# A change to a kernel

A Trainium2 kernel in Tile for eight cores. Each change is traced through the code before it is run; then its result is given, and at the end why.

## The inputs

From the reference program:

~~~python
kernel_name = 'mk_metaformer_d1_conv_nhwc128_9d13c5'
~~~

The reference program's inputs, by name, type and shape, before any split over the cores:

~~~text
x: bfloat16 [4, 256, 128, 128]
L0_conv_wq: bfloat16 [256, 256]
L0_conv_wk: bfloat16 [256, 256]
L0_conv_wv: bfloat16 [256, 256]
L0_conv_wo: bfloat16 [256, 256]
L0_conv_rq: bfloat16 [16, 16, 128, 128]
L0_conv_rk: bfloat16 [16, 16, 128, 128]
L0_conv_rv: bfloat16 [16, 16, 128, 128]
L0_conv_Gq: bfloat16 [16, 1, 1, 1]
L0_conv_Gk: bfloat16 [16, 1, 1, 1]
L0_conv_Gv1: bfloat16 [16, 1, 1, 1]
L0_conv_Gv2: bfloat16 [16, 1, 1, 1]
L0_ffn_gate_w: bfloat16 [64, 128]
L0_ffn_gate_b: bfloat16 [64]
L0_ffn_weight1: bfloat16 [64, 129, 512]
L0_ffn_weight2: bfloat16 [64, 513, 128]
~~~

## The kernel

This version passes the check below.

~~~python
import concourse.bass as bass
from concourse import mybir
from concourse.masks import make_identity
dt = mybir.dt
AF = mybir.ActivationFunctionType
ALU = mybir.AluOpType
AX = mybir.AxisListType
GROUPS = [list(range(8))]
CORES = ("core_a", "core_b", "hbm")
def input_shard_spec():
    return {
        "x": (None, None, CORES, None),
        "L0_conv_rq": (None, CORES, None, None),
        "L0_conv_rk": (None, CORES, None, None),
        "L0_conv_rv": (None, CORES, None, None),
        "L0_conv_Gq": (CORES, None, None, None),
        "L0_conv_Gk": (CORES, None, None, None),
        "L0_ffn_weight1": (CORES, None, None),
        "L0_ffn_weight2": (CORES, None, None),
    }
def kernel(tc, ins, outs):
    nc = tc.nc
    f32, bf16 = dt.float32, dt.bfloat16
    x = ins["x"]
    out = outs[0]
    ACT, DVE, POOL, PE, SP = nc.scalar, nc.vector, nc.gpsimd, nc.tensor, nc.sync
    QK = 2 * 32 * 1024
    VV = 128 * 384
    SLOT = QK + VV
    snd = [nc.dram_tensor(f"snd{n}", [8, SLOT], bf16) for n in range(8)]
    rcv = [nc.dram_tensor(f"rcv{n}", [8, SLOT], bf16) for n in range(8)]
    abd = [nc.dram_tensor(f"abd{k}", [4, 8, 32, 512], bf16) for k in range(8)]
    crd = [nc.dram_tensor(f"crd{n}", [8, 128, 20], f32) for n in range(4)]
    ord_ = [nc.dram_tensor(f"ord{n}", [8, 8, 128], f32) for n in range(4)]
    def coll(stream, out_ap, in_ap, rearrange=None, repeat=None, ns=15000, sizes=None):
        with tc.collective(replica_groups=GROUPS, shared_outs=[out_ap], sems=1, stream=stream) as cc:
            (recv,) = cc.sems
            inc = cc.remote_dma_broadcast_einops(out_ap, in_ap, remote_sem=recv, rearrange=rearrange, repeat=repeat, sizes=sizes)
            cc.wait_inc(recv, inc, acquire=[out_ap], expected_ns=ns)
    from contextlib import ExitStack
    top = ExitStack()
    cst = top.enter_context(tc.sbuf_pool(name="cst", bufs=1))
    ident = cst.tile([128, 128], bf16, name="ident")
    make_identity(nc, ident[:])
    ACT.preload_act_table_set("natural_log_exp_and_others")
    main = ExitStack()
    big = main.enter_context(tc.sbuf_pool(name="big", bufs=1))
    wk = main.enter_context(tc.sbuf_pool(name="wk", bufs=1))
    ps = main.enter_context(tc.psum_pool(name="ps", bufs=1))
    def WK(tag, bufs, shape, dtype):
        return wk.tile(shape, dtype, tag=tag, bufs=bufs, name=tag)
    def SM(shape, dtype, name):
        return wk.tile(shape, dtype, tag="sm_" + name, bufs=1 if name == "st" else 2, name=name)
    def MISC(shape, dtype, name):
        return ps.tile(shape, dtype, tag="misc", bufs=2, name=name)
    def ACC(name):
        return ps.tile([128, 512], f32, tag="acc", bufs=2, name=name)
    def XT(u, eng=None):
        n, gb = u // 2, u % 2
        xt = WK("xt", 2, [128, 2, 8, 128], bf16)
        (eng or ACT).dma_start(xt[:], x[n, :, :, :].rearrange("(k p) g j -> p k g j", p=128)[:, :, 8 * gb:8 * gb + 8, :])
        return xt
    xts = {0: XT(0, SP)}
    wT = {}
    for nm in ("wq", "wk", "wv", "wo"):
        raw = WK("qs", 2, [128, 2, 256], bf16)
        SP.dma_start(raw[:], ins["L0_conv_" + nm][:, :].rearrange("(m p) c -> p m c", p=128))
        wt = cst.tile([128, 2, 256], bf16, name=nm + "T")
        for kh in range(2):
            pt = MISC([128, 2, 128], bf16, "pt")
            for m in range(2):
                PE.transpose(pt[:, m, :], raw[:, m, kh * 128:(kh + 1) * 128], ident[:])
            if nm in ("wq", "wk"):
                for m in range(2):
                    DVE.tensor_copy(wt[:, kh, m * 128:(m + 1) * 128].rearrange("p (h d c) -> p h d c", h=2, d=4),
                                    pt[:, m, :].rearrange("p (d h c) -> p h d c", d=4, h=2))
            else:
                DVE.tensor_copy(wt[:, kh, :], pt[:].rearrange("p a b -> p (a b)"))
        wT[nm] = wt
    gv1 = cst.tile([128, 16], f32, name="gv1")
    gv1b = cst.tile([128, 16], bf16, name="gv1b")
    SP.dma_start(gv1b[:], ins["L0_conv_Gv1"][:, :, :, :].rearrange("a b c d -> (a b c d)").partition_broadcast(128))
    DVE.tensor_copy(gv1[:], gv1b[:])
    vs = big.tile([128, 8, 8, 48], bf16, name="vs")
    POOL.memset(vs[:, :, :, 16:32], 0.0)
    def ln_params(st, rows, eps, neg):
        m2 = SM([128, rows], f32, f"m2{rows}")
        df = SM([128, rows], f32, f"df{rows}")
        var = SM([128, rows], f32, f"var{rows}")
        rs = SM([128, rows], f32, f"rs{rows}")
        DVE.tensor_tensor(m2[:], st[:, :, 1], st[:, :, 4], ALU.add)
        DVE.tensor_tensor(df[:], st[:, :, 1], st[:, :, 4], ALU.subtract)
        DVE.tensor_tensor(var[:], st[:, :, 2], st[:, :, 5], ALU.add)
        DVE.tensor_tensor(df[:], df[:], df[:], ALU.mult)
        DVE.tensor_scalar(df[:], df[:], 0.25, eps, op0=ALU.mult, op1=ALU.add)
        DVE.scalar_tensor_tensor(var[:], var[:], 1.0 / 128, df[:], op0=ALU.mult, op1=ALU.add)
        ACT.activation(rs[:], var[:], AF.Ln)
        ACT.activation(rs[:], rs[:], AF.Exp, scale=-0.5)
        if neg:
            DVE.scalar_tensor_tensor(m2[:], m2[:], -0.5, rs[:], op0=ALU.mult, op1=ALU.mult)
        else:
            DVE.tensor_scalar(m2[:], m2[:], 0.5, None, op0=ALU.mult)
        return m2, rs
    PS = {}
    def pre_stats(u, part):
        v3 = xts[u][:].rearrange("p k g j -> p (k g) j")
        if part == 0:
            PS[u] = dict(st=SM([128, 16, 6], f32, "st16"))
        st = PS[u]["st"]
        for r in range(8 * part, 8 * part + 8):
            DVE.bn_stats(st[:, r, :], v3[:, r, :])
        if part == 1:
            PS[u]["mr"] = ln_params(st, 16, 1e-6, False)
    def pre_apply(u, part):
        v3 = xts[u][:].rearrange("p k g j -> p (k g) j")
        mean, rs = PS[u]["mr"]
        for r in range(8 * part, 8 * part + 8):
            DVE.tensor_scalar(v3[:, r, :], v3[:, r, :], mean[:, r:r + 1], rs[:, r:r + 1], op0=ALU.subtract, op1=ALU.mult)
    def pre_conv(u, idx):
        m, qk, ck = idx // 4, idx // 2 % 2, idx % 2
        xt = xts[u]
        if ck == 0:
            PS[u]["qs"] = WK("qs", 2, [128, 4, 8, 32], bf16)
        qs = PS[u]["qs"]
        wt = wT["wq" if qk == 0 else "wk"]
        pq = MISC([128, 4, 4, 32], f32, "pq")
        for kh in range(2):
            PE.matmul(pq[:].rearrange("p a b c -> p (a b c)"), wt[:, kh, m * 128:(m + 1) * 128],
                      xt[:, kh, 4 * ck:4 * ck + 4, :].rearrange("p a b -> p (a b)"), start=kh == 0, stop=kh == 1)
        ACT.activation(qs[:, :, 4 * ck:4 * ck + 4, :], pq[:].rearrange("p g a b -> p a g b"), AF.Copy)
        if ck == 1:
            for h in range(2):
                o = h * 32768 + qk * 16384
                d = snd[u][4 * m:4 * m + 4, o:o + 16384].rearrange("d (c f) -> d c f", c=16)
                POOL.dma_start(d, qs[64 * h:64 * h + 64, :, :, :].rearrange("p a b c -> p (a b c)"))
    def pre_v(u, g2):
        xt = xts[u]
        pv = MISC([128, 2, 256], f32, "pv")
        for gg in range(2):
            for kh in range(2):
                PE.matmul(pv[:, gg, :], xt[:, kh, 2 * g2 + gg, :], wT["wv"][:, kh, :], start=kh == 0, stop=kh == 1)
        for gg in range(2):
            o = vs[:, :, 2 * g2 + gg, :].rearrange("w d (h c) -> w d h c", c=16)[:, :, 0:3:2, :]
            i0 = pv[:, gg, :].rearrange("w (d h c) -> w d h c", d=8, h=2)
            i1 = gv1[:].rearrange("w (d h) -> w d h", h=2).unsqueeze(3).to_broadcast([128, 8, 2, 16])
            DVE.tensor_tensor(o, i0, i1, ALU.mult)
    def pre_send(u):
        POOL.dma_start(snd[u][:, QK:].rearrange("d (w f) -> w d f", w=128), vs[:].rearrange("w d g c -> w d (g c)"))
        coll("qkv", rcv[u][:, :].flatten(), snd[u][:, :].flatten(), rearrange="R (S c) -> S (R c)")
    def pre_ln(u):
        for part in range(2):
            pre_stats(u, part)
        for part in range(2):
            pre_apply(u, part)
    def pre_all(u):
        pre_ln(u)
        for i in range(8):
            pre_conv(u, i)
        for i in range(4):
            pre_v(u, i)
        pre_send(u)
    pre_all(0)
    xts[1] = XT(1, SP)
    gsc_b = cst.tile([128, 2], bf16, name="gsc_b")
    gsc = cst.tile([128, 2], f32, name="gsc")
    for blk in range(8):
        g = ins["L0_conv_Gq"] if blk % 2 == 0 else ins["L0_conv_Gk"]
        ACT.dma_start(gsc_b[16 * blk:16 * blk + 16, :], g[:, :, :, :].rearrange("a b c d -> (a b c d)").partition_broadcast(16))
    DVE.tensor_copy(gsc[:], gsc_b[:])
    Tb = []
    for k in range(2):
        t1 = big.tile([128, 4, 4, 8, 32], bf16, tag=f"T1_{k}", bufs=1, name=f"T1_{k}")
        t2 = big.tile([128, 2, 2, 4, 8, 32], bf16, tag=f"T2_{k}", bufs=1, name=f"T2_{k}")
        POOL.memset(t1[:], 0.0)
        POOL.memset(t2[:], 0.0)
        Tb.append((t1, t2))
    Rh = [big.tile([128, 2, 32, 128], bf16, tag=f"R{h}", bufs=1, name=f"R{h}") for h in range(2)]
    for h in range(2):
        for rt in range(2):
            for jin in range(2):
                for qk in range(2):
                    src = ins["L0_conv_rq"] if qk == 0 else ins["L0_conv_rk"]
                    p0 = 64 * rt + 32 * jin + 16 * qk
                    v = src[:, h, :, :].rearrange("c (jp jn g) w -> c jp jn (g w)", jp=2, jn=2)
                    (SP if rt else ACT).dma_start(
                        Rh[h][p0:p0 + 16, :, :, :].rearrange("p a b c -> p a (b c)"), v[:, :, jin, :]
                    )
    for h in range(2):
        DVE.tensor_scalar(Rh[h][:], Rh[h][:], gsc[:, h:h + 1], None, op0=ALU.mult)
    pre_all(1)
    xts[2] = XT(2, SP)
    pre_ln(2)
    gv2b = cst.tile([128, 1], bf16, name="gv2b")
    gv2 = cst.tile([128, 1], f32, name="gv2")
    ACT.dma_start(gv2b[:], ins["L0_conv_Gv2"][:, 0, 0, :].unsqueeze(1).to_broadcast([16, 8, 1]))
    DVE.tensor_copy(gv2[:], gv2b[:])
    rvT = big.tile([128, 128, 48], bf16, name="rvT")
    POOL.memset(rvT[:, :, 16:32], 0.0)
    def rv_setup(h):
        rvr = WK("xt", 2, [128, 16, 128], bf16)
        ACT.dma_start(
            rvr[:].rearrange("p a b -> p (a b)"),
            ins["L0_conv_rv"][:, h, :, :].rearrange("c (jh jl) w -> c jh (jl w)", jh=8),
        )
        DVE.tensor_scalar(rvr[:], rvr[:], gv2[:], None, op0=ALU.mult)
        for jq in range(4):
            pt = MISC([128, 4, 128], bf16, "pt")
            for a in range(4):
                PE.transpose(pt[:, a, :], rvr[:, jq * 4 + a, :], ident[:])
            o = rvT[:].rearrange("w (jh jl) c -> w jl jh c", jl=16)
            for a in range(4):
                DVE.tensor_copy(
                    o[:, jq * 4 + a, :, 32 * h:32 * h + 16],
                    pt[:, a, :].rearrange("w (c jh) -> w jh c", jh=8),
                )
    gwT = cst.tile([128, 64], bf16, name="gwT")
    gwr = cst.tile([64, 128], bf16, name="gwr")
    SP.dma_start(gwr[:], ins["L0_ffn_gate_w"][:, :])
    ptg = MISC([128, 64], bf16, "pt")
    PE.transpose(ptg[:], gwr[:], ident[0:64, 0:64])
    DVE.tensor_copy(gwT[:], ptg[:])
    gbb = cst.tile([128, 1], bf16, name="gbb")
    gb_ = cst.tile([128, 1], f32, name="gb_")
    for m in range(2):
        SP.dma_start(gbb[64 * m:64 * m + 64, :], ins["L0_ffn_gate_b"][:].unsqueeze(1))
    DVE.tensor_copy(gb_[:], gbb[:])
    pm16 = cst.tile([128, 1], f32, name="pm16")
    POOL.memset(pm16[0:64, :], 0.0)
    POOL.memset(pm16[64:128, :], 16.0)
    vts, K1s, Es, ABs, lgs = {}, {}, {}, {}, {}
    def load_v(u):
        vt = big.tile([128, 8, 8, 48], bf16, tag="vt", bufs=1, name="vt")
        SP.dma_start(vt[:].rearrange("w s g c -> w s (g c)"), rcv[u][:, QK:].rearrange("s (w f) -> w s f", w=128))
        vts[u] = vt
    def loads(k):
        u, h = k // 2, k % 2
        rq = rcv[u][:, h * 32768:(h + 1) * 32768]
        T1, T2 = Tb[k % 2]
        K1 = big.tile([128, 8, 128], bf16, tag="K1", bufs=2, name="K1")
        K1r = WK("K1r", 1, [128, 4, 8, 32], bf16)
        SP.dma_start(K1r[:].rearrange("p a b c -> p (a b c)"), rq[:, 16384:].rearrange("s (c f) -> s c f", c=16))
        K1s[k] = (K1, K1r)
        for i in range(8):
            SP.dma_start(
                T1[16 * i:16 * i + 16, i % 4, :, :, :].rearrange("p a b c -> p (a b c)"),
                rq[i, 0:16384].rearrange("(c f) -> c f", c=16))
        rt2 = rq.rearrange("i (q f) -> q i f", q=32)
        for rt in range(2):
            for jin in range(2):
                p0 = 64 * rt + 32 * jin
                for jp in range(2):
                    f0 = (2 * jp + jin) * 256
                    SP.dma_start(
                        T2[p0:p0 + 32, jp, jin, :, :, :].rearrange("p i g j -> p i (g j)"),
                        rt2[:, 4 * rt:4 * rt + 4, f0:f0 + 256],
                    )
    def k1copy(k):
        K1, K1r = K1s[k]
        DVE.tensor_copy(K1[:].rearrange("p g (a b) -> p a g b", a=4), K1r[:])
    nbs = {}
    def scores(k, jgb):
        h = k % 2
        T1, T2 = Tb[k % 2]
        K1 = K1s[k][0]
        if jgb == 0:
            Es[k] = big.tile([128, 8, 2, 16, 32], bf16, tag="E", bufs=3, name="E")
            nbs[k] = SM([128, 1], f32, "nb")
        E, nb = Es[k], nbs[k]
        sc = ps.tile([128, 2, 512], f32, tag="sc", bufs=2, name="sc")
        for g in range(8):
            for rt in range(2):
                r0 = 64 * rt
                PE.matmul(
                    sc[:, rt, :].rearrange("w (a b i g) -> w a b i g", a=4, b=4, i=4)[:, :, :, :, g],
                    K1[r0:r0 + 64, g, :],
                    T1[r0:r0 + 64, :, :, g, 4 * jgb:4 * jgb + 4].rearrange("p i a b -> p a b i"),
                    start=g == 0, stop=False, skip_group_check=True,
                )
        for jp in range(2):
            for jg in range(4):
                for rt in range(2):
                    r0 = 64 * rt
                    PE.matmul(
                        sc[:, rt, :].rearrange("w (a b i) -> w a b i", a=4, b=4)[:, 2 * jp:2 * jp + 2, jg, :],
                        Rh[h][r0:r0 + 64, jp, 4 * jgb + jg, :],
                        T2[r0:r0 + 64, jp, :, :, :, 4 * jgb + jg].rearrange("p a i g -> p a (i g)"),
                        start=False, stop=jp == 1 and jg == 3, skip_group_check=True,
                    )
        if jgb == 0:
            mx = SM([128, 1], f32, "mx")
            DVE.tensor_reduce(mx[:], sc[:].rearrange("w a b -> w (a b)"), axis=AX.X, op=ALU.max)
            DVE.tensor_scalar(nb[:], mx[:], -1.0 / 16, 12.0, op0=ALU.mult, op1=ALU.add)
        ACT.activation(E[:, jgb, :, :, :].rearrange("w a b c -> w (a b c)"), sc[:].rearrange("w a b -> w (a b)"),
                       AF.Exp, bias=nb[:], scale=1.0 / 16)
    rzs = {}
    def zsum(k):
        E = Es[k]
        rz = SM([128, 2, 32], f32, "rz")
        rzb = SM([128, 2, 32], bf16, "rzb")
        for rt in range(2):
            pz = ACC("pz")
            for jgb in range(8):
                PE.matmul(pz[:], ident[:], E[:, jgb, rt, :, :].rearrange("w a b -> w (a b)"), start=jgb == 0, stop=jgb == 7)
            DVE.tensor_reduce(rz[:, rt, :], pz[:].rearrange("w (a i) -> w i a", a=16), axis=AX.X, op=ALU.add)
        DVE.reciprocal(rz[:], rz[:])
        DVE.tensor_copy(rzb[:], rz[:])
        rzs[k] = rzb
    def norm(k, rt):
        E = Es[k]
        DVE.tensor_tensor(E[:, :, rt, :, :], E[:, :, rt, :, :],
                          rzs[k][:, rt, :].unsqueeze(1).unsqueeze(1).to_broadcast([128, 8, 16, 32]), ALU.mult)
    def ab_tile(u, q):
        vt = vts[u]
        E2 = (Es[2 * u], Es[2 * u + 1])
        if q == 0:
            ABs[u] = WK("ab", 1, [128, 8, 512], bf16)
        AB = ABs[u]
        if q < 4:
            ic = q
            pa = ACC("pa")
            for h in range(2):
                for il in range(2):
                    i = 2 * ic + il
                    ev = E2[h][:, :, i // 4, :, :].rearrange("w jb (a b) ig -> w a jb b ig", a=4)
                    for g2 in range(2):
                        for t in range(4):
                            g8 = 4 * g2 + t
                            PE.matmul(
                                pa[32 * t:32 * t + 32, il * 256 + g2 * 128: il * 256 + (g2 + 1) * 128].rearrange("p (a b c) -> p a b c", a=4, b=8),
                                vt[:, i, g8, 16 * h:16 * h + 32],
                                ev[:, :, :, :, (i % 4) * 8 + g8],
                                start=h == 0 and il == 0 and g2 == 0, stop=h == 1, skip_group_check=True,
                                tile_position=(0, 32 * t),
                            )
            ABC(AB[:, 2 * ic:2 * ic + 2, 0:256], pa[:].rearrange("p (a b) -> p a b", a=2))
        else:
            jc = q - 4
            pb = ACC("pb")
            for h in range(2):
                for jl in range(8):
                    jg = 8 * jc + jl
                    for jq in range(4):
                        PE.matmul(
                            pb[32 * jq:32 * jq + 32, jl * 64:(jl + 1) * 64].rearrange("p (r i) -> p r i", r=2),
                            rvT[:, 32 * jq + jg, 16 * h:16 * h + 32],
                            E2[h][:, jg // 4, :, 4 * jq + jg % 4, :],
                            start=h == 0 and jl == 0, stop=h == 1, skip_group_check=True,
                            tile_position=(0, 32 * jq),
                        )
            ABC(AB[:, :, 256:512].rearrange("p i (j g) -> p i j g", g=8)[:, :, 8 * jc:8 * jc + 8, :],
                pb[:].rearrange("p (j i g) -> p i j g", j=8, i=8))
        if q == 7:
            coll("ab", abd[u][:, :, :, :], AB[:], rearrange="R (t c) S F -> S t R c F", ns=12000, sizes={"t": 4})
    abc_n = [0]
    def ABC(o, i):
        abc_n[0] += 1
        if abc_n[0] % 2:
            ACT.activation(o, i, AF.Copy)
        else:
            DVE.tensor_copy(o, i)
    txq = []
    outq = []
    def tx_piece(n, gb, m, gh, tb):
        tr = WK("tr", 2, [128, 8, 4, 128], bf16)
        coll("t", tr[:], tb[:, 4 * gh:4 * gh + 4, :], repeat="R p g j -> S p R g j")
        ov = out[n, m * 128:(m + 1) * 128, :, :].rearrange("p (r q) j -> p r q j", r=8)[:, :, 8 * gb + 4 * gh:8 * gb + 4 * gh + 4, :]
        outq.append((ov, tr))
    def tx():
        if txq:
            tx_piece(*txq.pop(0))
        if len(outq) > 1 or (outq and not txq):
            ov, tr = outq.pop(0)
            SP.dma_start(ov, tr[:])
    P = {}
    def ldx(u, m):
        n, gb = u // 2, u % 2
        xr = WK("xr", 1, [128, 8, 128], bf16)
        ACT.dma_start(xr[:], x[n, m * 128:(m + 1) * 128, 8 * gb:8 * gb + 8, :])
        P[u]["xr"] = xr
    def post_load(u):
        n, gb = u // 2, u % 2
        if gb == 0:
            lgs[n] = big.tile([128, 2048], f32, tag="lg", bufs=1, name="lg")
        P[u] = {}
        ldx(u, 0)
        ABr = WK("ab", 1, [128, 2, 4, 512], bf16)
        for k in range(2):
            ACT.dma_start(ABr[:, k, :, :], abd[u][:, 4 * k:4 * k + 4, :, :].rearrange("t s c f -> (s c) t f"))
        P[u]["ab"] = ABr
    def wo(u, m, gh):
        p = P[u]
        if gh == 0:
            p[m] = WK("tb", 2, [128, 8, 128], bf16)
        xr, ABr, tb = p["xr"], p["ab"], p[m]
        pw = MISC([128, 4, 128], f32, "pw")
        PE.matmul(pw[:].rearrange("p a b -> p (a b)"), ident[:], xr[:, 4 * gh:4 * gh + 4, :].rearrange("p a b -> p (a b)"),
                  start=True, stop=False)
        for k in range(2):
            PE.matmul(pw[:], wT["wo"][:, k, m * 128:(m + 1) * 128], ABr[:, k, :, gh * 128:(gh + 1) * 128], start=False, stop=False)
        for k in range(2):
            PE.matmul(
                pw[:].rearrange("p g (q j) -> p g q j", q=4), wT["wo"][:, k, m * 128:(m + 1) * 128],
                ABr[:, k, :, 256:512].rearrange("p q (j g) -> p g q j", g=8)[:, 4 * gh:4 * gh + 4, :, :],
                start=False, stop=k == 1)
        ACT.activation(tb[:, 4 * gh:4 * gh + 4, :], pw[:], AF.Copy)
        if gh == 1 and m == 0:
            ldx(u, 1)
        txq.append((u // 2, u % 2, m, gh, tb))
    def pstats(u, m):
        st = SM([128, 8, 6], f32, "st8")
        for r in range(8):
            DVE.bn_stats(st[:, r, :], P[u][m][:, r, :])
        P[u][("mr", m)] = ln_params(st, 8, 1e-5, True)
    def papply(u, m):
        nm, rs = P[u][("mr", m)]
        ln = WK("ln", 2, [128, 8, 128], bf16)
        for r in range(8):
            ACT.activation(ln[:, r, :], P[u][m][:, r, :], AF.Identity, scale=rs[:, r:r + 1], bias=nm[:, r:r + 1])
        P[u][("ln", m)] = ln
    def gate(u, m, gq):
        ln = P[u][("ln", m)]
        lT = WK("lT", 1, [128, 512], bf16)
        pt = MISC([128, 4, 128], bf16, "pt")
        for a in range(4):
            PE.transpose(pt[:, a, :], ln[:, 4 * gq + a, :], ident[:])
        DVE.tensor_copy(lT[:], pt[:].rearrange("p a b -> p (a b)"))
        P[u][("lT", m, gq)] = lT
    def gate2(u, m, gq):
        lg = lgs[u // 2]
        lT = P[u][("lT", m, gq)]
        pl = MISC([128, 512], f32, "pl")
        PE.matmul(pl[64 * m:64 * m + 64, :], gwT[:], lT[:], start=True, stop=True, tile_position=(0, 64 * m))
        c0 = (u % 2) * 1024 + gq * 512
        ACT.activation(lg[64 * m:64 * m + 64, c0:c0 + 512], pl[64 * m:64 * m + 64, :], AF.Identity, bias=gb_[64 * m:64 * m + 64, :])
    def cand(n):
        lg = lgs[n]
        meta = SM([128, 20], f32, "meta")
        ix = SM([128, 8], dt.uint32, "ix")
        DVE.max(meta[:, 0:8], lg[:])
        DVE.max_index(ix[:], meta[:, 0:8], lg[:])
        ng = SM([128, 1], f32, "ng")
        DVE.tensor_scalar(ng[:], meta[:, 0:1], -1.0, None, op0=ALU.mult)
        se = SM([128, 2], f32, "se")
        for z in range(2):
            junk = WK("qs", 2, [128, 1024], bf16)
            ACT.activation(junk[:], lg[:, 1024 * z:1024 * z + 1024], AF.Exp, bias=ng[:], accum_out=se[:, z:z + 1])
        DVE.tensor_tensor(meta[:, 16:17], se[:, 0:1], se[:, 1:2], ALU.add)
        lo = SM([128, 8], dt.uint32, "lo")
        hi = SM([128, 8], dt.uint32, "hi")
        DVE.tensor_scalar(lo[:], ix[:], 127, None, op0=ALU.bitwise_and)
        DVE.tensor_scalar(hi[:], ix[:], 7, None, op0=ALU.logical_shift_right)
        lof = SM([128, 8], f32, "lof")
        hif = SM([128, 8], f32, "hif")
        DVE.tensor_copy(lof[:], lo[:])
        DVE.tensor_copy(hif[:], hi[:])
        tmp = SM([128, 8], f32, "tmp")
        DVE.tensor_scalar(tmp[:], pm16[:].to_broadcast([128, 8]), 1024.0, None, op0=ALU.mult)
        DVE.tensor_tensor(tmp[:], tmp[:], hif[:], ALU.add)
        DVE.scalar_tensor_tensor(meta[:, 8:16], lof[:], 128.0, tmp[:], op0=ALU.mult, op1=ALU.add)
        DVE.memset(meta[:, 17:20], 0.0)
        coll("cand", crd[n][:, :, :], meta[:], repeat="R p f -> S R p f", ns=8000)
    io = cst.tile([128, 128], f32, name="io")
    POOL.iota(io[:], [[1, 128]], base=0, channel_multiplier=0, allow_small_or_imprecise_dtypes=True)
    toks = cst.tile([128, 4, 4], f32, name="toks")
    prob = cst.tile([128, 4, 4], f32, name="prob")
    lms = {}
    def cand_load(n):
        lm = W[n]["lm"]
        for hf in range(2):
            SP.dma_start(lm[64 * hf:64 * hf + 64, :, :], crd[n][:, :, :].rearrange("r (m e) f -> e (r m) f", m=2))
    def merge(n):
        lm, Lc, Tk = W[n]["lm"], W[n]["Lc"], W[n]["Tk"]
        DVE.tensor_copy(Lc[:].rearrange("p (a k) -> p a k", k=8), lm[:, :, 0:8])
        for r in range(8):
            DVE.tensor_scalar(Tk[:, 16 * r:16 * r + 16].rearrange("p (a k) -> p a k", k=8), lm[:, 2 * r:2 * r + 2, 8:16],
                              16.0 * r, None, op0=ALU.add)
        v8 = SM([128, 8], f32, "v8")
        pos = SM([128, 8], dt.uint32, "pos")
        posf = SM([128, 8], f32, "posf")
        DVE.max(v8[:], Lc[:])
        DVE.max_index(pos[:], v8[:], Lc[:])
        DVE.tensor_copy(posf[:], pos[:])
        ngm = SM([128, 1], f32, "ngm")
        DVE.tensor_scalar(ngm[:], v8[:, 0:1], -1.0, None, op0=ALU.mult)
        ew = SM([128, 16], f32, "ew")
        ACT.activation(ew[:], lm[:, :, 0], AF.Exp, bias=ngm[:])
        p8 = SM([128, 8], f32, "p8")
        ACT.activation(p8[:], v8[:], AF.Exp, bias=ngm[:])
        tot = SM([128, 1], f32, "tot")
        DVE.scalar_tensor_tensor(ew[:], ew[:], 1.0, lm[:, :, 16], op0=ALU.mult, op1=ALU.mult, accum_out=tot[:])
        DVE.reciprocal(tot[:], tot[:])
        t8 = SM([128, 8], f32, "t8")
        for k in range(8):
            DVE.scalar_tensor_tensor(Lc[:], io[:], posf[:, k:k + 1], Tk[:], op0=ALU.is_equal, op1=ALU.mult, accum_out=t8[:, k:k + 1])
        for hf in range(2):
            q = slice(64 * hf, 64 * hf + 64)
            DVE.tensor_copy(toks[q, n, :], t8[q, hf::2])
            DVE.tensor_scalar(prob[q, n, :], p8[q, hf::2], tot[q, :], None, op0=ALU.mult)
    W = {}
    def ffn_weights():
        i1, i2 = ins["L0_ffn_weight1"], ins["L0_ffn_weight2"]
        w1 = big.tile([128, 8, 512], bf16, tag="T1_0", bufs=1, name="w1")
        w2 = big.tile([128, 8, 4, 128], bf16, tag="T2_0", bufs=1, name="w2")
        w1b = big.tile([1, 8, 640], bf16, tag="R0", bufs=1, name="w1b")
        SP.dma_start(w1[:], i1[:, 0:128, :].rearrange("e d h -> d e h"))
        for e in range(8):
            SP.dma_start(w2[:, e, :, :], i2[e, 0:512, :].rearrange("(c p) o -> p c o", p=128))
        SP.dma_start(w1b[:, :, 0:512], i1[:, 128:129, :].rearrange("e d h -> d e h"))
        SP.dma_start(w1b[:, :, 512:640], i2[:, 512:513, :].rearrange("e d o -> d e o"))
        W.update(w1=w1, w2=w2, w1b=w1b)
    ones = cst.tile([1, 1], bf16, name="ones")
    DVE.memset(ones[:], 1.0)
    onec = cst.tile([128, 1], bf16, name="onec")
    DVE.memset(onec[:], 1.0)
    pmask = cst.tile([128, 8], bf16, name="pmask")
    pid = nc.vector.partition_id()
    eall = ident[:, 0:64]
    pm2 = cst.tile([128, 64], bf16, name="pm2")
    DVE.tensor_tensor(pm2[:], ident[:, 0:64], ident[:, 64:128], ALU.add)
    DVE.tensor_copy(pmask[:], pm2[:, bass.ds(pid * 8, 8)])
    F = {}
    def fbuf(n):
        return big.tile([128, 4096], bf16, tag="T1_1" if n % 2 == 0 else "T2_1", bufs=1, name=f"fb{n}")
    def consts():
        c = big.tile([128, 8192], bf16, tag="R1", bufs=1, name="fc")
        for n in range(4):
            o = 384 + 1664 * n
            W[n] = dict(
                lm=c[:, o:o + 640].bitcast(f32).rearrange("p (a b) -> p a b", b=20),
                Lc=c[:, o + 640:o + 896].bitcast(f32), Tk=c[:, o + 896:o + 1152].bitcast(f32),
                osb=c[:, o + 1152:o + 1408].bitcast(f32), o8=c[0:8, o + 1408:o + 1664].bitcast(f32))
        idf = c[:, 0:256].bitcast(f32)
        make_identity(nc, idf)
        tri = c[:, 256:384]
        POOL.memset(tri, 1.0)
        POOL.affine_select(tri, tri, pattern=[[1, 128]], compare_op=ALU.is_gt, fill=0.0, base=0, channel_multiplier=-1)
        W.update(idf=idf, tri=tri)
    def rows_of(n):
        return out[:, :, :, :].rearrange("n o i j -> (n o i) j")
    def f1a(n):
        fb = fbuf(n)
        Tr = fb[:, 0:512].rearrange("p (c d) -> p c d", c=4)
        F[n] = dict(fb=fb, Tr=Tr)
        gii = SM([128, 4], dt.uint32, "gii")
        DVE.tensor_scalar(gii[:], toks[:, n, :], 32768.0 * n, None, op0=ALU.add)
        for c in range(4):
            POOL.indirect_dma_start(out=Tr[:, c, :], out_offset=None, in_=rows_of(n),
                                    in_offset=bass.IndirectOffsetOnAxis(ap=gii[:, c:c + 1], axis=0))
        trow = ACC("trow")
        for c in range(4):
            PE.transpose(trow[:, 128 * c:128 * c + 128], toks[:, n, c:c + 1].to_broadcast([128, 128]), W["idf"])
        eq = fb[:, 512:2560].rearrange("p (c d) -> p c d", c=4)
        for c in range(4):
            DVE.tensor_scalar(eq[:, c, :], trow[:], toks[:, n, c:c + 1], None, op0=ALU.is_equal)
        eqd = fb[:, 2560:3072].rearrange("p (c d) -> p c d", c=4)
        for c in range(4):
            DVE.tensor_tensor(eqd[:, c, :], eq[:, c, 128 * c:128 * c + 128], W["tri"], ALU.mult)
        pcnt = ACC("pcnt")
        for d in range(4):
            for c in range(d + 1):
                PE.matmul(pcnt[:, d:d + 1], eq[:, c, 128 * d:128 * d + 128] if c < d else eqd[:, d, :], onec[:],
                          start=d == 0 and c == 0, stop=c == d, skip_group_check=True)
        si = SM([128, 4], f32, "si")
        sii = SM([128, 4], dt.uint32, "sii")
        DVE.scalar_tensor_tensor(si[:], pcnt[:, 0:4], 262144.0, toks[:, n, :], op0=ALU.mult, op1=ALU.add)
        DVE.tensor_scalar(sii[:], si[:], 32768.0 * n, None, op0=ALU.add)
        F[n].update(eq=eq, sii=sii)
    def f1b(n):
        fb, Tr = F[n]["fb"], F[n]["Tr"]
        st = SM([128, 4, 6], f32, "st4")
        for c in range(4):
            DVE.bn_stats(st[:, c, :], Tr[:, c, :])
        mean, rs = ln_params(st, 4, 1e-5, False)
        lr = fb[:, 3072:3584].rearrange("p (c d) -> p c d", c=4)
        for c in range(4):
            DVE.tensor_scalar(lr[:, c, :], Tr[:, c, :], mean[:, c:c + 1], rs[:, c:c + 1], op0=ALU.subtract, op1=ALU.mult)
        Pc = SM([128, 4, 8], bf16, "Pc")
        for c in range(4):
            DVE.tensor_scalar(Pc[:, c, :], pmask[:], prob[:, n, c:c + 1], None, op0=ALU.mult)
        pp = ACC("pp")
        for c in range(4):
            PE.matmul(pp[:, 0:8], lr[:, c, :], Pc[:, c, :], start=c == 0, stop=c == 3)
        plT = SM([128, 8], bf16, "plT")
        DVE.tensor_copy(plT[:], pp[:, 0:8])
        w1, w2, w1b = W["w1"], W["w2"], W["w1b"]
        ph = ACC("ph")
        for e in range(8):
            for c in range(4):
                PE.matmul(ph[:, 4 * e + c:4 * e + c + 1], w1[:, e, 128 * c:128 * c + 128], plT[:, e:e + 1],
                          start=e == 0 and c == 0, stop=False, skip_group_check=True)
        for e in range(8):
            for c in range(4):
                PE.matmul(ph[:, 4 * e + c:4 * e + c + 1], w1b[:, e, 128 * c:128 * c + 128], ones[:], start=False, stop=True, skip_group_check=True)
        hT = SM([128, 32], bf16, "hT")
        ACT.activation(hT[:], ph[:, 0:32], AF.Gelu)
        po = ACC("po")
        for e in range(8):
            for c in range(4):
                PE.matmul(po[:, e:e + 1], w2[:, e, c, :], hT[:, 4 * e + c:4 * e + c + 1], start=e == 0 and c == 0, stop=False, skip_group_check=True)
        for e in range(8):
            PE.matmul(po[:, e:e + 1], w1b[:, e, 512:640], ones[:], start=False, stop=True, skip_group_check=True)
        oT = SM([128, 8], f32, "oT")
        DVE.tensor_copy(oT[:], po[:, 0:8])
        pot = ACC("pot")
        PE.transpose(pot[0:8, 0:128], oT[:], W["idf"])
        o8 = W[n]["o8"]
        DVE.tensor_copy(o8[:], pot[0:8, 0:128])
        coll("o", ord_[n][:, :, :], o8[:], repeat="R p f -> S R p f", ns=8000)
    def f2(n):
        fb, Tr, eq, sii = (F[n][x_] for x_ in ("fb", "Tr", "eq", "sii"))
        osb = W[n]["osb"]
        for hf in range(2):
            SP.dma_start(osb[64 * hf:64 * hf + 64, :], ord_[n][:, :, :].rearrange("r e d -> (r e) d"))
        Ws = fb[:, 2560:3072].rearrange("p (c d) -> p c d", c=4)
        for c in range(4):
            DVE.tensor_scalar(Ws[:, c, :], osb[:], prob[:, n, c:c + 1], None, op0=ALU.mult)
        pr = ACC("pr")
        for d in range(4):
            for c in range(4):
                PE.matmul(pr[:, 128 * d:128 * d + 128], eq[:, c, 128 * d:128 * d + 128], Ws[:, c, :], start=c == 0, stop=c == 3)
        orow = fb[:, 3584:4096].rearrange("p (c d) -> p c d", c=4)
        DVE.tensor_tensor(orow, pr[:].rearrange("p (c d) -> p c d", c=4), Tr, ALU.add)
        for d in range(4):
            POOL.indirect_dma_start(
                out=rows_of(n), out_offset=bass.IndirectOffsetOnAxis(ap=sii[:, d:d + 1], axis=0),
                in_=orow[:, d, :], in_offset=None, bounds_check=131071, oob_is_err=False)
    E_ = mybir.EngineType
    with tc.manual_schedule(engines={E_.PE, E_.Activation, E_.DVE, E_.SP, E_.Pool}):
        load_v(0)
        loads(0)
        k1copy(0)
        loads(1)
        k1copy(1)
        def slot(u, s):
            k = 2 * u + s // 8
            w2, w3 = u + 2, u + 3
            if s in (0, 8) and k > 0:
                zsum(k - 1)
            if u == 0:
                if s in (4, 8):
                    rv_setup(s // 8)
            if s == 0 and u > 1:
                wo(u - 2, 0, 1)
            if s in (1, 2):
                if k > 0:
                    norm(k - 1, s - 1)
                if u > 1:
                    wo(u - 2, 1, s - 1)
            if s in (1, 2, 3) and w2 < 8:
                for i in ((0, 1), (2, 3, 4), (5, 6, 7))[s - 1]:
                    pre_conv(w2, i)
            if 4 <= s <= 7 and u > 0:
                ab_tile(u - 1, 2 * s - 8)
                ab_tile(u - 1, 2 * s - 7)
            if u > 1:
                if s == 3:
                    pstats(u - 2, 0)
                if s == 4:
                    pstats(u - 2, 1)
                if s == 5:
                    papply(u - 2, 0)
                if s == 7:
                    papply(u - 2, 1)
                if s == 9:
                    gate(u - 2, 0, 0)
                if s == 10:
                    gate2(u - 2, 0, 0)
                    gate(u - 2, 0, 1)
                if s == 11:
                    gate2(u - 2, 0, 1)
                    gate(u - 2, 1, 0)
                if s == 12:
                    gate2(u - 2, 1, 0)
                    gate(u - 2, 1, 1)
                if s == 13:
                    gate2(u - 2, 1, 1)
                    if u % 2 == 1:
                        cand((u - 3) // 2)
            if w2 < 8 and s in (9, 10):
                pre_v(w2, 2 * s - 18)
                pre_v(w2, 2 * s - 17)
                if s == 10:
                    pre_send(w2)
            if w3 < 8:
                if s == 8:
                    xts[w3] = XT(w3)
                if s in (11, 12):
                    pre_stats(w3, s - 11)
                if s in (13, 14):
                    pre_apply(w3, s - 13)
            if s in (11, 12):
                norm(k - 1, s - 11)
            if s in (2, 5, 8, 11):
                tx()
            if s == 13 and u > 0:
                post_load(u - 1)
            if s == 15 and u > 0:
                wo(u - 1, 0, 0)
            if s == 7 and u > 0:
                load_v(u)
        for u in range(8):
            for s in range(16):
                k = 2 * u + s // 8
                if u == 7 and s == 8:
                    ffn_weights()
                scores(k, s % 8)
                slot(u, s)
                if s % 8 == 7 and k + 2 < 16:
                    loads(k + 2)
                    k1copy(k + 2)
        def finish_post(u, first):
            for m, gh in ((0, 0), (0, 1), (1, 0), (1, 1)):
                if (m, gh) != (0, 0) or first:
                    wo(u, m, gh)
                if gh == 1:
                    pstats(u, m)
                    papply(u, m)
            for m in range(2):
                for gq in range(2):
                    gate(u, m, gq)
                    gate2(u, m, gq)
        zsum(15)
        norm(15, 0)
        norm(15, 1)
        wo(6, 0, 1)
        wo(6, 1, 0)
        wo(6, 1, 1)
        for q in range(8):
            ab_tile(7, q)
            if q == 1:
                pstats(6, 0)
                papply(6, 0)
            if q == 3:
                pstats(6, 1)
                papply(6, 1)
        post_load(7)
        for m in range(2):
            for gq in range(2):
                gate(6, m, gq)
                gate2(6, m, gq)
        while txq or outq:
            tx()
        consts()
        for n in range(3):
            cand_load(n)
        for n in range(2):
            merge(n)
            f1a(n)
            f1b(n)
        finish_post(7, True)
        while txq or outq:
            tx()
        cand(3)
        f2(0)
        f2(1)
        merge(2)
        f1a(2)
        f1b(2)
        cand_load(3)
        merge(3)
        f1a(3)
        f1b(3)
        f2(2)
        f2(3)
    main.close()
    top.close()
~~~

## The check

Each version is built for the chip and then run in the instruction-level simulator with its race detector on. The run must end, and the outputs must be finite and agree with the reference within bounds. A version can fail by a data race, a semaphore race, a deadlock, NaN or inf, wrong values, a read of memory that it has not written, or a refusal by the build. The simulator fills memory that was never written with NaN and refuses most reads of bytes that still belong to an earlier tile. Tile gives a tile its slot at its first write; tiles of one tag take their slots in the order in which the code first writes them, while other ready work may be reordered; a deadlock over slots is found when the kernel is built. The race detector takes semaphore waits and drains, with what follows from them, as order. Queue order serves between TensorE's matmuls and transposes, except in the row-tile case below; on another engine it does not order a compute instruction's write after an earlier compute instruction's read, whatever the distance. It also counts as data races, when nothing orders them, two engines on one PSUM bank and 32-partition quadrant, reads included; two matmuls from different row tiles of one tiling mode into one bank and quadrant; and two Pool instructions in which different Q7 cores both read or both write the same 16 partitions, the cores being counted from each operand's start partition. A wait on an engine's compute instruction covers its earlier compute instructions. Most reads of SBUF or PSUM bytes last written under another tensor's name are refused, padding included.

## Change 1, to the kernel above

~~~diff
--- before.py
+++ after.py
@@ -24,11 +24,9 @@
     x = ins["x"]
     out = outs[0]
     ACT, DVE, POOL, PE, SP = nc.scalar, nc.vector, nc.gpsimd, nc.tensor, nc.sync
-    QK = 2 * 32 * 1024
-    VV = 128 * 384
-    SLOT = QK + VV
-    snd = [nc.dram_tensor(f"snd{n}", [8, SLOT], bf16) for n in range(8)]
-    rcv = [nc.dram_tensor(f"rcv{n}", [8, SLOT], bf16) for n in range(8)]
+    rcq = [[nc.dram_tensor(f"rcq{u}_{h}", [8, 2, 16, 1024], bf16) for h in range(2)] for u in range(8)]
+    rcvv = [nc.dram_tensor(f"rcvv{u}", [8, 128, 384], bf16) for u in range(8)]
+    tall = [[nc.dram_tensor(f"tall{u}_{m}", [8, 128, 1024], bf16) for m in range(2)] for u in range(8)]
     abd = [nc.dram_tensor(f"abd{k}", [4, 8, 32, 512], bf16) for k in range(8)]
     crd = [nc.dram_tensor(f"crd{n}", [8, 128, 20], f32) for n in range(4)]
     ord_ = [nc.dram_tensor(f"ord{n}", [8, 8, 128], f32) for n in range(4)]
@@ -63,7 +61,7 @@
     xts = {0: XT(0, SP)}
     wT = {}
     for nm in ("wq", "wk", "wv", "wo"):
-        raw = WK("qs", 2, [128, 2, 256], bf16)
+        raw = WK("xr", 2, [128, 2, 256], bf16)
         SP.dma_start(raw[:], ins["L0_conv_" + nm][:, :].rearrange("(m p) c -> p m c", p=128))
         wt = cst.tile([128, 2, 256], bf16, name=nm + "T")
         for kh in range(2):
@@ -72,7 +70,7 @@
                 PE.transpose(pt[:, m, :], raw[:, m, kh * 128:(kh + 1) * 128], ident[:])
             if nm in ("wq", "wk"):
                 for m in range(2):
-                    DVE.tensor_copy(wt[:, kh, m * 128:(m + 1) * 128].rearrange("p (h d c) -> p h d c", h=2, d=4),
+                    DVE.tensor_copy(wt[:, kh, :].rearrange("p (h m d c) -> p h m d c", h=2, m=2, d=4)[:, :, m, :, :],
                                     pt[:, m, :].rearrange("p (d h c) -> p h d c", d=4, h=2))
             else:
                 DVE.tensor_copy(wt[:, kh, :], pt[:].rearrange("p a b -> p (a b)"))
@@ -83,7 +81,7 @@
     DVE.tensor_copy(gv1[:], gv1b[:])
     vs = big.tile([128, 8, 8, 48], bf16, name="vs")
     POOL.memset(vs[:, :, :, 16:32], 0.0)
-    def ln_params(st, rows, eps, neg):
+    def ln_a(st, rows, eps):
         m2 = SM([128, rows], f32, f"m2{rows}")
         df = SM([128, rows], f32, f"df{rows}")
         var = SM([128, rows], f32, f"var{rows}")
@@ -96,11 +94,17 @@
         DVE.scalar_tensor_tensor(var[:], var[:], 1.0 / 128, df[:], op0=ALU.mult, op1=ALU.add)
         ACT.activation(rs[:], var[:], AF.Ln)
         ACT.activation(rs[:], rs[:], AF.Exp, scale=-0.5)
+        return m2, rs
+    def ln_b(p, neg):
+        m2, rs = p
         if neg:
             DVE.scalar_tensor_tensor(m2[:], m2[:], -0.5, rs[:], op0=ALU.mult, op1=ALU.mult)
         else:
             DVE.tensor_scalar(m2[:], m2[:], 0.5, None, op0=ALU.mult)
-        return m2, rs
+    def ln_params(st, rows, eps, neg):
+        p = ln_a(st, rows, eps)
+        ln_b(p, neg)
+        return p
     PS = {}
     def pre_stats(u, part):
         v3 = xts[u][:].rearrange("p k g j -> p (k g) j")
@@ -117,22 +121,19 @@
         for r in range(8 * part, 8 * part + 8):
             DVE.tensor_scalar(v3[:, r, :], v3[:, r, :], mean[:, r:r + 1], rs[:, r:r + 1], op0=ALU.subtract, op1=ALU.mult)
     def pre_conv(u, idx):
-        m, qk, ck = idx // 4, idx // 2 % 2, idx % 2
+        h, qk, ck = idx // 4, idx // 2 % 2, idx % 2
         xt = xts[u]
-        if ck == 0:
-            PS[u]["qs"] = WK("qs", 2, [128, 4, 8, 32], bf16)
+        if idx % 4 == 0:
+            PS[u]["qs"] = WK("qs", 2, [128, 2, 4, 8, 32], bf16)
         qs = PS[u]["qs"]
         wt = wT["wq" if qk == 0 else "wk"]
         pq = MISC([128, 4, 4, 32], f32, "pq")
         for kh in range(2):
-            PE.matmul(pq[:].rearrange("p a b c -> p (a b c)"), wt[:, kh, m * 128:(m + 1) * 128],
+            PE.matmul(pq[:].rearrange("p a b c -> p (a b c)"), wt[:, kh, h * 128:(h + 1) * 128],
                       xt[:, kh, 4 * ck:4 * ck + 4, :].rearrange("p a b -> p (a b)"), start=kh == 0, stop=kh == 1)
-        ACT.activation(qs[:, :, 4 * ck:4 * ck + 4, :], pq[:].rearrange("p g a b -> p a g b"), AF.Copy)
-        if ck == 1:
-            for h in range(2):
-                o = h * 32768 + qk * 16384
-                d = snd[u][4 * m:4 * m + 4, o:o + 16384].rearrange("d (c f) -> d c f", c=16)
-                POOL.dma_start(d, qs[64 * h:64 * h + 64, :, :, :].rearrange("p a b c -> p (a b c)"))
+        ACT.activation(qs[:, qk, :, 4 * ck:4 * ck + 4, :], pq[:].rearrange("p g a b -> p a g b"), AF.Copy)
+        if idx % 4 == 3:
+            coll("qk", rcq[u][h][:, :, :, :], qs[:].rearrange("p a b c d -> p a (b c d)"), rearrange="R (S c) A F -> S R A c F")
     def pre_v(u, g2):
         xt = xts[u]
         pv = MISC([128, 2, 256], f32, "pv")
@@ -145,8 +146,7 @@
             i1 = gv1[:].rearrange("w (d h) -> w d h", h=2).unsqueeze(3).to_broadcast([128, 8, 2, 16])
             DVE.tensor_tensor(o, i0, i1, ALU.mult)
     def pre_send(u):
-        POOL.dma_start(snd[u][:, QK:].rearrange("d (w f) -> w d f", w=128), vs[:].rearrange("w d g c -> w d (g c)"))
-        coll("qkv", rcv[u][:, :].flatten(), snd[u][:, :].flatten(), rearrange="R (S c) -> S (R c)")
+        coll("v", rcvv[u][:, :, :], vs[:].rearrange("w d g c -> w d (g c)"), rearrange="R P S F -> S R P F")
     def pre_ln(u):
         for part in range(2):
             pre_stats(u, part)
@@ -230,21 +230,21 @@
     vts, K1s, Es, ABs, lgs = {}, {}, {}, {}, {}
     def load_v(u):
         vt = big.tile([128, 8, 8, 48], bf16, tag="vt", bufs=1, name="vt")
-        SP.dma_start(vt[:].rearrange("w s g c -> w s (g c)"), rcv[u][:, QK:].rearrange("s (w f) -> w s f", w=128))
+        SP.dma_start(vt[:].rearrange("w s g c -> w s (g c)"), rcvv[u][:, :, :].rearrange("s w f -> w s f"))
         vts[u] = vt
     def loads(k):
         u, h = k // 2, k % 2
-        rq = rcv[u][:, h * 32768:(h + 1) * 32768]
+        rq = rcq[u][h]
         T1, T2 = Tb[k % 2]
         K1 = big.tile([128, 8, 128], bf16, tag="K1", bufs=2, name="K1")
-        K1r = WK("K1r", 1, [128, 4, 8, 32], bf16)
-        SP.dma_start(K1r[:].rearrange("p a b c -> p (a b c)"), rq[:, 16384:].rearrange("s (c f) -> s c f", c=16))
+        K1r = WK("K1r", 2, [128, 4, 8, 32], bf16)
+        SP.dma_start(K1r[:].rearrange("p a b c -> p (a b c)"), rq[:, 1, :, :])
         K1s[k] = (K1, K1r)
         for i in range(8):
             SP.dma_start(
                 T1[16 * i:16 * i + 16, i % 4, :, :, :].rearrange("p a b c -> p (a b c)"),
-                rq[i, 0:16384].rearrange("(c f) -> c f", c=16))
-        rt2 = rq.rearrange("i (q f) -> q i f", q=32)
+                rq[i, 0, :, :])
+        rt2 = rq[:, :, :, :].rearrange("i a c f -> (a c) i f")
         for rt in range(2):
             for jin in range(2):
                 p0 = 64 * rt + 32 * jin
@@ -358,31 +358,25 @@
             ACT.activation(o, i, AF.Copy)
         else:
             DVE.tensor_copy(o, i)
-    txq = []
-    outq = []
-    def tx_piece(n, gb, m, gh, tb):
-        tr = WK("tr", 2, [128, 8, 4, 128], bf16)
-        coll("t", tr[:], tb[:, 4 * gh:4 * gh + 4, :], repeat="R p g j -> S p R g j")
-        ov = out[n, m * 128:(m + 1) * 128, :, :].rearrange("p (r q) j -> p r q j", r=8)[:, :, 8 * gb + 4 * gh:8 * gb + 4 * gh + 4, :]
-        outq.append((ov, tr))
-    def tx():
-        if txq:
-            tx_piece(*txq.pop(0))
-        if len(outq) > 1 or (outq and not txq):
-            ov, tr = outq.pop(0)
-            SP.dma_start(ov, tr[:])
+    def tx(u, m):
+        coll("t", tall[u][m][:, :, :], P[u][m][:].rearrange("p g j -> p (g j)"), repeat="R p f -> S R p f")
+    def put(u, m):
+        n, gb = u // 2, u % 2
+        ov = out[n, m * 128:(m + 1) * 128, :, :].rearrange("p (r q) j -> r p q j", r=8)[:, :, 8 * gb:8 * gb + 8, :]
+        SP.dma_start(ov.rearrange("r p g j -> r p (g j)"), tall[u][m][:, :, :])
     P = {}
     def ldx(u, m):
         n, gb = u // 2, u % 2
-        xr = WK("xr", 1, [128, 8, 128], bf16)
+        xr = WK("xr", 2, [128, 8, 128], bf16)
         ACT.dma_start(xr[:], x[n, m * 128:(m + 1) * 128, 8 * gb:8 * gb + 8, :])
-        P[u]["xr"] = xr
+        P[u][("xr", m)] = xr
     def post_load(u):
         n, gb = u // 2, u % 2
         if gb == 0:
             lgs[n] = big.tile([128, 2048], f32, tag="lg", bufs=1, name="lg")
         P[u] = {}
         ldx(u, 0)
+        ldx(u, 1)
         ABr = WK("ab", 1, [128, 2, 4, 512], bf16)
         for k in range(2):
             ACT.dma_start(ABr[:, k, :, :], abd[u][:, 4 * k:4 * k + 4, :, :].rearrange("t s c f -> (s c) t f"))
@@ -390,8 +384,8 @@
     def wo(u, m, gh):
         p = P[u]
         if gh == 0:
-            p[m] = WK("tb", 2, [128, 8, 128], bf16)
-        xr, ABr, tb = p["xr"], p["ab"], p[m]
+            p[m] = WK("tb", 3, [128, 8, 128], bf16)
+        xr, ABr, tb = p[("xr", m)], p["ab"], p[m]
         pw = MISC([128, 4, 128], f32, "pw")
         PE.matmul(pw[:].rearrange("p a b -> p (a b)"), ident[:], xr[:, 4 * gh:4 * gh + 4, :].rearrange("p a b -> p (a b)"),
                   start=True, stop=False)
@@ -403,15 +397,13 @@
                 ABr[:, k, :, 256:512].rearrange("p q (j g) -> p g q j", g=8)[:, 4 * gh:4 * gh + 4, :, :],
                 start=False, stop=k == 1)
         ACT.activation(tb[:, 4 * gh:4 * gh + 4, :], pw[:], AF.Copy)
-        if gh == 1 and m == 0:
-            ldx(u, 1)
-        txq.append((u // 2, u % 2, m, gh, tb))
     def pstats(u, m):
         st = SM([128, 8, 6], f32, "st8")
         for r in range(8):
             DVE.bn_stats(st[:, r, :], P[u][m][:, r, :])
-        P[u][("mr", m)] = ln_params(st, 8, 1e-5, True)
+        P[u][("mr", m)] = ln_a(st, 8, 1e-5)
     def papply(u, m):
+        ln_b(P[u][("mr", m)], True)
         nm, rs = P[u][("mr", m)]
         ln = WK("ln", 2, [128, 8, 128], bf16)
         for r in range(8):
@@ -419,7 +411,7 @@
         P[u][("ln", m)] = ln
     def gate(u, m, gq):
         ln = P[u][("ln", m)]
-        lT = WK("lT", 1, [128, 512], bf16)
+        lT = WK("lT", 3, [128, 512], bf16)
         pt = MISC([128, 4, 128], bf16, "pt")
         for a in range(4):
             PE.transpose(pt[:, a, :], ln[:, 4 * gq + a, :], ident[:])
@@ -442,7 +434,7 @@
         DVE.tensor_scalar(ng[:], meta[:, 0:1], -1.0, None, op0=ALU.mult)
         se = SM([128, 2], f32, "se")
         for z in range(2):
-            junk = WK("qs", 2, [128, 1024], bf16)
+            junk = WK("xr", 2, [128, 1024], bf16)
             ACT.activation(junk[:], lg[:, 1024 * z:1024 * z + 1024], AF.Exp, bias=ng[:], accum_out=se[:, z:z + 1])
         DVE.tensor_tensor(meta[:, 16:17], se[:, 0:1], se[:, 1:2], ALU.add)
         lo = SM([128, 8], dt.uint32, "lo")
@@ -653,46 +645,43 @@
                 ab_tile(u - 1, 2 * s - 8)
                 ab_tile(u - 1, 2 * s - 7)
             if u > 1:
+                v_ = u - 2
+                if s == 2:
+                    tx(v_, 0)
                 if s == 3:
-                    pstats(u - 2, 0)
+                    pstats(v_, 0)
                 if s == 4:
-                    pstats(u - 2, 1)
+                    pstats(v_, 1)
                 if s == 5:
-                    papply(u - 2, 0)
+                    tx(v_, 1)
+                    papply(v_, 0)
                 if s == 7:
-                    papply(u - 2, 1)
+                    papply(v_, 1)
+                if 9 <= s <= 12:
+                    gate(v_, (s - 9) // 2, (s - 9) % 2)
+                if 11 <= s <= 14:
+                    gate2(v_, (s - 11) // 2, (s - 11) % 2)
                 if s == 9:
-                    gate(u - 2, 0, 0)
-                if s == 10:
-                    gate2(u - 2, 0, 0)
-                    gate(u - 2, 0, 1)
-                if s == 11:
-                    gate2(u - 2, 0, 1)
-                    gate(u - 2, 1, 0)
-                if s == 12:
-                    gate2(u - 2, 1, 0)
-                    gate(u - 2, 1, 1)
+                    put(v_, 0)
                 if s == 13:
-                    gate2(u - 2, 1, 1)
-                    if u % 2 == 1:
-                        cand((u - 3) // 2)
+                    put(v_, 1)
+                if s == 15 and u % 2 == 1:
+                    cand((u - 3) // 2)
             if w2 < 8 and s in (9, 10):
                 pre_v(w2, 2 * s - 18)
                 pre_v(w2, 2 * s - 17)
                 if s == 10:
                     pre_send(w2)
             if w3 < 8:
-                if s == 8:
+                if s == 6:
                     xts[w3] = XT(w3)
                 if s in (11, 12):
                     pre_stats(w3, s - 11)
-                if s in (13, 14):
-                    pre_apply(w3, s - 13)
+                if s in (14, 15):
+                    pre_apply(w3, s - 14)
             if s in (11, 12):
                 norm(k - 1, s - 11)
-            if s in (2, 5, 8, 11):
-                tx()
-            if s == 13 and u > 0:
+            if s == 12 and u > 0:
                 post_load(u - 1)
             if s == 15 and u > 0:
                 wo(u - 1, 0, 0)
@@ -713,6 +702,7 @@
                 if (m, gh) != (0, 0) or first:
                     wo(u, m, gh)
                 if gh == 1:
+                    tx(u, m)
                     pstats(u, m)
                     papply(u, m)
             for m in range(2):
@@ -729,17 +719,20 @@
             ab_tile(7, q)
             if q == 1:
                 pstats(6, 0)
+            if q == 3:
                 papply(6, 0)
-            if q == 3:
                 pstats(6, 1)
+            if q == 5:
                 papply(6, 1)
         post_load(7)
         for m in range(2):
             for gq in range(2):
                 gate(6, m, gq)
                 gate2(6, m, gq)
-        while txq or outq:
-            tx()
+        tx(6, 0)
+        tx(6, 1)
+        put(6, 0)
+        put(6, 1)
         consts()
         for n in range(3):
             cand_load(n)
@@ -748,8 +741,8 @@
             f1a(n)
             f1b(n)
         finish_post(7, True)
-        while txq or outq:
-            tx()
+        put(7, 0)
+        put(7, 1)
         cand(3)
         f2(0)
         f2(1)
~~~

### Trace

1. Hunks in the diff's order.
 - `snd`/`rcv` give way to `rcq[u][h]` [8,2,16,1024], `rcvv[u]` [8,128,384] and `tall[u][m]` [8,128,1024], all in DRAM.
 - `raw` moves from tag `qs` to `xr` (2 slots). wq/wk columns are regrouped as (h m d c).
 - `ln_params` is split into `ln_a` and `ln_b`.
 - `pre_conv` iterates by h; `qs` grows to [128,2,4,8,32]; the SBUF tile is sent directly on stream "qk". `vs` is sent directly on stream "v".
 - `load_v` and `loads` read the new buffers; `K1r` goes from 1 to 2 slots.
 - `tx`/`put` replace `tr`, `txq` and `outq`. `xr` has 2 slots, `tb` 3, `lT` 3; `junk` moves to `xr`.
 - `slot`: tx, put, gate2, cand, post_load and pre_apply are moved; `xts[w3] = XT(w3)` moves from s=8 to s=6.
 - The tail order follows the same changes.

2. Weight columns and the qk exchange. `pt[:, m, :]` is (d h c), with 4·2·16 = 128. The destination column is h·128 + m·64 + d·16 + c. With `wt[:, kh, h*128:(h+1)*128]` the output partition is (m d c), so S = 4m+d, the same destination as the old `4 * m:4 * m + 4`. `"R (S c) A F -> S R A c F"` gives each core [R=8, A=2, c=16, F=1024], which is `rcq`'s shape. `qs` is allocated at idx 0 and 4 and filled by idx 3 and 7 before the send. Values and written bytes agree.

3. `loads`. `rq[:, 1, :, :]` is k, [8,16,1024] into [128,1024], the same shape pair as in the old line. `rq[i, 0, :, :]` is q. In `rt2`, (a c) merges because the a stride 16384 equals 16·1024, and `f0` is unchanged. This closes.

4. `load_v`. The old source was `"s (w f) -> w s f"`. The new one is `.rearrange("s w f -> s w f")`, an identity of shape [8,128,384], against a destination of [128,8,384] (w, s, gc). Is an unequal shape refused? The `K1r` load pairs [128,1024] with [8,16,1024] in the passing kernel, so unequal shapes with equal element counts have been built. Both sides here hold 393216 elements. Copied in linear order, partition w receives source elements from 3072·w on. That is core w//16, positions 8·(w%16) to 8·(w%16)+7, instead of position w of every core. For w=0 the destination gets positions 0 to 7 of core 0. The values are finite but belong to the wrong positions. This is a value fault if the kernel reaches execution.

5. Space. `qs` +4096, `xr` +2048, `K1r` +2048, `tb` +2048 and `lT` +2048 make +12288 bytes per partition. The removed `tr` frees 2·8192 = 16384. The net is −4096, so SBUF shrinks.

6. `put`. `ov` is [8,128,8,128], merged to [8,128,1024] because the g stride is 128. `tall` is [8,128,1024] from `"R p f -> S R p f"`, acquired by the collective. The core order r agrees on both sides. This closes.

7. Tag `xr` with `junk`. At odd u>1, `post_load(u-1)` at s=12 fills both slots, and `cand` at s=15 wants one. Slot 0 is released by `wo(u-1,0,1)`, which comes at s=0 of the next u (for u=7, in the tail). Can PE get there while ACT waits at `junk`?
 - `pw` of `wo(u-1,0,0)` takes the misc slot evacuated at s=13.
 - `scores` takes the `sc` slot freed by the Exp of s=14.
 - The two `pz` tiles take `acc` slots freed at s=8.
 - `pw` of `wo(u-1,0,1)` takes the misc slot evacuated at s=14.
 PE passes on its own, `junk` proceeds, and the second `junk` can reuse that slot. There is no cycle here.

8. Tags `lT`, `tb` and `ab`. At s=11 three `lT` are live; `gate2` at s=11 frees the first before the fourth at s=12. The fourth `tb` comes at s=1, after the readers of the oldest (tx at s=2 and papply at s=7 of the earlier u). `ab` alternates: AB at s=4..7, ABr at s=12, last read at s=2. All close.

9. Tag `xt`, 2 slots, with the moved `XT`. The users are `xts[...]` and, in `rv_setup`, `rvr = WK("xt", 2, [128, 16, 128], bf16)`. `xts[0]` and `xts[1]` are finished by `pre_all(0)` and `pre_all(1)`. On entering the loop `xts[2]` holds one slot, B. Its readers are `pre_conv(2, i)` at u=0, s=1..3 and `pre_v(w2, ...)` at s=9 and 10. The first trip at u=0:
 - s=4: `rv_setup(0)` writes `rvr` into slot A; its transposes read it and A becomes free.
 - s=6: `w3 = 3 < 8`, so `xts[3] = XT(3)` takes slot A. Its later readers are pre_stats at s=11 and 12, pre_apply at s=14 and 15, and pre_conv/pre_v at u=1.
 - s=8: `rv_setup(1)` needs a slot for its `rvr`. A holds `xts[3]` until u=1, s=10. B holds `xts[2]` until `pre_v(2, 3)` at u=0, s=10.

10. Can B be released first? `pre_v(2, ...)` runs on PE after the transposes `PE.transpose(pt[:, a, :], rvr[:, jq * 4 + a, :], ident[:])` of s=8, and those need the new `rvr`. The section is `tc.manual_schedule` over PE, Activation, DVE, SP and Pool, so PE keeps code order. Even without that, `pt` and `pv` share tag `misc`, whose tiles are first written in code order, so `pv` cannot precede the `pt` tiles. The cycle is: the `rvr` load waits for B, B waits for `pre_v(2, 3)`, and that waits behind transposes that wait for the `rvr` load. Before the change, `XT(3)` came at s=8 after `rv_setup(1)` in the slot body, so `rvr` took A and only the `XT(3)` load had to wait.

11. Later trips. For u≥1 no `rvr` exists. `XT(u+3)` at s=6 takes the slot of `xts[u+1]`, whose last reader was at s=10 of the preceding u. The cycle exists only at u=0, but that trip always runs.

12. Ranking. The slot cycle of steps 9 and 10 is present on every schedule and is found when slots are assigned in the build, before any value is computed. The untransposed `load_v` would give wrong values, but only in a version that runs. A refusal of its shapes is possible but is weakened by the `K1r` pair. The forecast is a deadlock over the `xt` slots.

Verdict before the run: it deadlocks (chance of passing: 2 in 100).

### Result

The version deadlocked.

~~~text
concourse.bass_interp.DeadlockException: Deadlock detected!
Tile xt_1020 (needed by I-1021, InstDMACopy from kernel.py::201) is waiting for a slot of tag 'xt' (without tag= or offset=, a tile's tag is its name) of pool 'wk' (bufs=2); all of that tag's slots are held by xt_451, xt_901.
If the tiles on a line above must be live at the same time, raise bufs= for their tag or give some of them another tag.
Core 0, ins I-1022, InstTensorScalarPtr from kernel.py::205 deadlocked waiting for instruction I-1021, InstDMACopy from kernel.py::201 to complete in instruction I-1022
Core 0, ins I-1024, InstMatmult from kernel.py::209 deadlocked waiting for instruction I-1021, InstDMACopy from kernel.py::201 to complete in instruction I-1024
Core 0, ins I-1024, InstMatmult from kernel.py::209 deadlocked waiting for instruction I-1022, InstTensorScalarPtr from kernel.py::205 to complete in instruction I-1024
Core 0, ins I-1025, InstMatmult from kernel.py::209 deadlocked waiting for instruction I-1021, InstDMACopy from kernel.py::201 to complete in instruction I-1025
Core 0, ins I-1025, InstMatmult from kernel.py::209 deadlocked waiting for instruction I-1022, InstTensorScalarPtr from kernel.py::205 to complete in instruction I-1025
Core 0, ins I-1025, InstMatmult from kernel.py::209 deadlocked waiting for instruction I-1024, InstMatmult from kernel.py::209 to start in instruction I-1025
Core 0, ins I-1026, InstMatmult from kernel.py::209 deadlocked waiting for instruction I-1025, InstMatmult from kernel.py::209 to start in instruction I-1026
Core 0, ins I-1026, InstMatmult from kernel.py::209 deadlocked waiting for 
~~~

## Trying a fix

Steps 9 and 10 found it: `xt_1020` is the second `rvr`; its holders `xt_451` and `xt_901` are likely `xts[2]` and `xts[3]`. The repair can write that `rvr` before `XT(3)`; running `rv_setup(1)` at s=5 does so and keeps the moved prefetch.

~~~diff
--- before.py
+++ after.py
@@ -630,6 +630,6 @@
                 zsum(k - 1)
             if u == 0:
-                if s in (4, 8):
-                    rv_setup(s // 8)
+                if s in (4, 5):
+                    rv_setup(s - 4)
             if s == 0 and u > 1:
                 wo(u - 2, 0, 1)
~~~

At s=5 the second `rvr` reuses the slot that the s=4 transposes release, and `XT(3)` at s=6 waits only for the s=5 transposes, while `xts[2]` keeps the other slot. No tile is added. A hidden fault remains possible in the values of the `load_v` copy, in the direct SBUF sends, or in `junk` on tag `xr`, whose wait PE can clear through `wo(u-1, 0, 1)`. Chance of passing: 72 in 100.

The patched version passed the check.

The run confirms that calling `rv_setup(1)` at s=5, before `XT(3)`, clears the deadlock; it was not made on a chip. The patch cures the fault and keeps `XT(3)` at s=6, giving up the spacing between the two `rv_setup` calls. Placing `XT(3)` after `rv_setup(1)` at u=0 would also do by the code, but would take back that part of the move. That the holders are `xts[2]` and `xts[3]` was inferred.

## Why change 1 failed

Tile gives a tile its slot at its first write, and the slot comes back only after all accesses of the tile that holds it. With 2 slots for tag `xt`, a third tile may not be needed by work queued ahead of the last readers of both holders. In the passing kernel before the change, `XT(3)` came at s=8 after `rv_setup(1)`, so `rvr` took the free slot and `XT(3)` waited only for its transposes.

On a chip. The build stops while the instructions are being ordered, so no program exists and nothing reaches a chip.

The trace in hindsight. The forecast was right. Steps 9 and 10 decided it.

Step 4 ends with "This is a value fault if the kernel reaches execution", and the run does not bear that out: the patched version keeps the `load_v` of change 1, and its outputs agree with the reference within the bounds. Step 12 repeats the claim: "would give wrong values". The copy pairs the elements in another order than step 4 says: `"s w f -> w s f"` is not an identity, and both sides are [128,8,384].

Step 8 names `papply` at s=7 as a reader of the oldest `tb`. The tile whose slot the fourth `tb` takes is the m=0 one, which `papply(v_, 0)` reads at s=5; the conclusion stands.

The result settles that the order of first writes on `xt` alone blocked the build, since calling `rv_setup(1)` earlier sufficed.

To carry over. When a change moves a tile's first write earlier in a manually scheduled loop, list every user of its tag, setup helpers included, and check that a slot is free at each one's first write without needing work queued behind it.
